# A change to a kernel

A Trainium2 kernel in raw Bass. Each change is traced through the code before it is run; then its result is given, and at the end why.

## The inputs

From the reference program:

~~~python
kernel_name = 'mk_hybrid_d1_jaxref_r8_c8e238'
~~~

The reference program's inputs, by name, type and shape:

~~~text
L0_attn_a_x: float32 [4, 512, 256]
L0_attn_a_W_Q: float32 [16, 256, 128]
L0_attn_a_W_K: float32 [16, 256, 128]
L0_attn_a_W_V: float32 [16, 256, 128]
L0_attn_a_W_O: float32 [16, 128, 256]
L0_attn_a_b_Q: float32 [16, 128]
L0_attn_a_b_K: float32 [16, 128]
L0_attn_a_b_V: float32 [16, 128]
L0_attn_a_b_O: float32 [256]
L0_attn_b_Wqa: float32 [256, 64]
L0_attn_b_Wqb: float32 [64, 3072]
L0_attn_b_Wkva: float32 [256, 128]
L0_attn_b_Wkvb: float32 [64, 4096]
L0_attn_b_Wout: float32 [2048, 256]
L0_ffn_conv_w: float32 [256, 2]
L0_ffn_Wq: float32 [256, 128]
L0_ffn_Wk: float32 [256, 128]
L0_ffn_Wv: float32 [256, 256]
L0_ffn_Wg: float32 [256, 256]
L0_ffn_router_w: float32 [16, 16, 2]
L0_ffn_Wout: float32 [256, 256]
~~~

## The kernel

This version passes the check below. Parts that the changes do not touch are left out, as marked.

~~~python
from contextlib import ExitStack
import numpy as np
import concourse.bass as bass
from concourse import mybir
F32 = mybir.dt.float32
F32R = mybir.dt.float32r
ALU = mybir.AluOpType
ACT = mybir.ActivationFunctionType
AX = mybir.AxisListType
P = 128
BATCH, SEQ, DM = 4, 512, 256
TOK = BATCH * SEQ
NT = TOK // P
TPB = SEQ // P
KT = DM // P
HEADS = 16
DH = 128
GH = 2
NG = HEADS // GH
GW = GH * DH
ROPE = 64
RANK = 64
NOPE = 128
MIX_DK, MIX_DV, MIX_H = 128, 256, 16
MIX_HDK, MIX_HDV = MIX_DK // MIX_H, MIX_DV // MIX_H
EPS = 1e-5
MASKED = -1.0e30
SCALE_A = float(DH) ** -0.5
SCALE_B = float(NOPE + ROPE) ** -0.5
MIX_LOGIT = MIX_DK + MIX_DV
MIX_K = MIX_LOGIT + 2 * MIX_H
MIX_V = MIX_K + BATCH * MIX_DK
MIX_COLS = MIX_V + MIX_DV
MIX_WORDS = KT * MIX_COLS + KT * DM
GWORDS = 2048
PAIRS = BATCH * (BATCH + 1) // 2
FIRST = [0, 4, 7, 9]
UNITS_A = NG * BATCH * GH
UNITS_B = BATCH * HEADS
PAIRS_B = UNITS_B // 2
PER_B = HEADS
MIX_ORDER = {
# ... lines 43 to 71 left out
class Tally:
    def __init__(self, sem):
        self.sem, self.value, self.told = sem, {}, 0
    def expect(self, *key):
        self.value[key] = len(self.value) + 1
    def after(self, *key):
        return self.sem, self.value[key]
    def next(self, *key):
        self.told += 1
        assert self.value[key] == self.told, (self.sem, key)
        return self.sem
class Once:
    def __init__(self, engine):
        self.engine, self.passed = engine, {}
    def wait_ge(self, sem, value):
        if self.passed.get(id(sem), 0) < value:
            self.passed[id(sem)] = value
            self.engine.wait_ge(sem, value)
def place(n):
    return n // 8, (n % 8) // 2, n % 2
def plan():
    steps, due, clock = [], [], [0]
    def do(*step):
        steps.append(step)
    def after(delay, *step):
        due.append((clock[0] + delay, step))
    def flush():
        clock[0] += 1
        now = [s for t, s in due if t <= clock[0]]
        due[:] = [(t, s) for t, s in due if t > clock[0]]
        steps.extend(now)
    def logits(which):
        do("m_logit", which)
        do("m_centre", which)
    do("stats", 0)
    do("rstd", 0, 4)
    do("a_norm", 0)
    for b in range(1, BATCH):
        do("stats", b)
    do("rstd", 4, NT)
    for f in range(KT):
        do("a_turn", 0, f)
    do("a_w0")
    for which in range(2):
        do("a_proj", 0, which)
        after(1, "a_proj_lo", 0, which)
    flush()
    todo = []
    for n in range(UNITS_A + 5):
        g, b, hh = place(n)
        if n in (0, 1, 3, 5):
            do("a_bias", (n + 1) // 2)
        if n % 8 in (1, 2, 3, 4) and g + 1 < NG:
            do("a_wsplit", g + 1, n % 8 - 1)
        if n == UNITS_A - 4:
            logits(0)
        if UNITS_A - 4 <= n < UNITS_A - 1:
# ... lines 129 to 178 left out
    do("rstd", 0, NT)
    def latent(b, part):
        if part == 0:
            do("b_norm", b)
# ... lines 183 to 195 left out
    def swapped(p):
        do("b_swap", p)
        after(1, "b_swap_sin", p)
    def query(n):
        do("b_query", n)
        after(1, "b_rotate", n)
        after(2, "b_high", n)
        after(3, "b_low", n)
    for part in range(3):
# ... lines 205 to 253 left out
def hybrid_program(nc, x, wa, ba, bo, ident, mask_tri, wqa, wqb_t, wqb_pe, wqb_sw, wkva, wkvbk_t, wkvbv_t,
                   wout_b, rope_tab, conv_w, wmix, wv_t, router, wmix_out, rot_tab, out):
    top = ExitStack()
    with top:
        def sem(name):
            return top.enter_context(nc.semaphore(name))
        def allocator(stack):
            return lambda name, shape, dt=F32: stack.enter_context(nc.sbuf_tensor(name, shape, dt))
        keep = allocator(top)
        bank = [top.enter_context(nc.psum_tensor(f"bank{i}", [P, 512], F32)) for i in range(8)]
        X = keep("X", [P, NT, DM])
# ... lines 265 to 267 left out
        mask = keep("mask", [P, SEQ])
        stats = keep("stats", [P, NT, 6])
        moments = keep("moments", [P, NT, 2])
        std = keep("std", [P, NT])
        rstd = keep("rstd", [P, NT])
        xn = keep("xn", [P, 4, DM])
        raw = keep("raw", [P, MIX_WORDS])
# ... lines 275 to 283 left out
        W_hi = al("a_W_hi", [P, 2, GWORDS], F32R)
        W_lo = al("a_W_lo", [P, 2, GWORDS], F32R)
        bias = al("a_bias", [P, 3, HEADS])
        bo_bc = al("a_bo", [P, DM])
# ... lines 288 to 334 left out
        CT = al("b_CT", [P, 2, TPB, RANK])
# ... lines 336 to 340 left out
        PT = al("b_PT", [P, 4, TPB, SEQ])
# ... lines 342 to 350 left out
        def of_op(a, z, pattern, **kw):
            return [t[:, a:z].rearrange(pattern, **kw) for t in (OP_hi, OP_lo)]
# ... lines 353 to 357 left out
        def wq(t, s): return t[:, s, 0:512].rearrange("p (k h e) -> p k h e", k=KT, h=GH)
        def wk(t, s): return t[:, s, 512:1024].rearrange("p (k h e) -> p k h e", k=KT, h=GH)
        def wv(t, s): return t[:, s, 1024:1536].rearrange("p (k n) -> p k n", k=KT)
        def wo(t, s): return t[:, s, 1536:2048].rearrange("p (h d) -> p h d", h=GH)
        def mix_cols(t, a, z):
            return t[:, 0:KT * MIX_COLS].rearrange("p (k n) -> p k n", k=KT)[:, :, a:z]
        def mix_out_w(t):
            return t[:, KT * MIX_COLS:MIX_WORDS].rearrange("p (k n) -> p k n", k=KT)
        def by_head(ap):
            return ap.rearrange("p m (h d) -> p m h d", d=MIX_HDV)
        def key_heads(ap):
            return ap.rearrange("p k (h f) -> p k h f", f=MIX_HDK)
        dma_x = [sem(f"x_loaded{b}") for b in range(BATCH)]
        dma_const = sem("masks_loaded")
        dma_small = sem("mix_tables_loaded")
        dma_mix = [sem("mix_loaded0"), sem("mix_loaded1")]
        dma_w = [sem(f"wa_loaded{g}") for g in range(NG)]
        dma_bias = sem("biases_loaded")
        dma_bw = sem("b_weights_loaded")
        dma_heads = sem("b_heads_loaded")
        dma_tabs = sem("rope_loaded")
        dma_out = sem("out_stored")
        def tally(name):
            return Tally(sem(name))
        summed, aggregated, eps_added, rooted, inverted = (
            tally(n) for n in ("stats_summed", "stats_aggregated", "eps_added", "std_rooted", "rstd_inverted"))
        scaled, xn_made, xn_turned, xt_high, xt_low = (
            tally(n) for n in ("a_scaled", "xn_made", "xn_turned", "xt_high", "xt_low"))
        w_first_high, w_scaled, w_high, w_split, o_biased = (
            tally(n) for n in ("wa_first_high", "wa_scaled", "wa_high", "wa_split", "x_biased"))
        first_norm = tally("b_first_normed")
        projected, qk_high, qk_low, v_made, v_high, v_low = (
            tally(n) for n in ("a_projected", "a_qk_high", "a_qk_low", "a_v_made", "a_v_high", "a_v_low"))
        scored, maxed, exped, inv, normed = (
            [tally(f"{t}_{n}") for t in "ab"] for n in ("scored", "maxed", "exped", "rinv", "normed"))
        turned, pt_high, pt_low = (tally(n) for n in ("a_p_turned", "a_pt_high", "a_pt_low"))
        valued, z_high, z_low, o_made, x_added = (
            tally(n) for n in ("a_valued", "a_z_high", "a_z_low", "a_o_made", "a_x_added"))
        logit_made, logit_kept, v_summed, v_mean_made, v_centred = (
            tally(n) for n in ("m_logit_made", "m_logit_kept", "m_v_summed", "m_v_mean", "m_v_centred"))
        key_parts, keys_made, mix_high, mix_split = (
# ... lines 399 to 426 left out
        STEPS = plan()
        bank_of, holder = {}, {}
        rings = {"acc": 0, "s": 0, "t": 0, "cols": 0}
        def take(who, k, freed, *key):
            bank_of[who] = (k, holder.get(k))
            holder[k] = (freed, key)
        def ring(name, banks):
            rings[name] += 1
            return banks[(rings[name] - 1) % len(banks)]
        def acc():
            return ring("acc", (5, 6, 7))
        rstd_runs = 0
        rstd_of = {}
        for at, (step, *k) in enumerate(STEPS):
# ... lines 441 to 447 left out
                    t.expect(rstd_runs)
                rstd_runs += 1
            elif step == "a_norm":
                xn_made.expect("a", *k)
            elif step == "a_turn":
                take((step, *k), acc(), xt_low, *k)
                for t in (xn_turned, xt_high, xt_low):
                    t.expect(*k)
            elif step == "a_w0":
                scaled.expect()
                w_first_high.expect()
                w_split.expect(0, 3)
            elif step == "a_bias":
                o_biased.expect(*k)
            elif step == "a_wsplit":
                if k[1] == 0:
                    w_scaled.expect(*k)
                w_high.expect(*k)
                w_split.expect(*k)
            elif step == "a_proj":
                take((step, *k), acc(), qk_low, *k)
                projected.expect(*k)
                qk_high.expect(*k)
            elif step == "a_proj_lo":
                qk_low.expect(*k)
            elif step == "a_v":
# ... lines 474 to 660 left out
        LAST_A = (UNITS_A // 2 - 1, 1)
        LAST_B = (PAIRS_B - 1, 1)
        MIX_LOADS = 64
        block = top.enter_context(nc.Block())
        @block.sync
        def _(e):
            q = Once(e)
            def load_heads(r):
                hs = slice(4 * r, 4 * r + 4)
                for rep in range(2):
                    e.dma_start(qbt[:, :, rep, :], wqb_t[:, hs, :]).then_inc(dma_heads, 16)
                e.dma_start(kbt[:, :, :], wkvbk_t[:, hs, :]).then_inc(dma_heads, 16)
                e.dma_start(vbt[:, :, :], wkvbv_t[:, hs, :]).then_inc(dma_heads, 16)
                e.dma_start(wo_b[:, :, :], wout_b[:, hs, :]).then_inc(dma_heads, 16)
                for half in range(2):
                    e.dma_start(wq_raw[64 * half:64 * half + 64, :, :], wqb_pe[:, hs, :]).then_inc(dma_heads, 16)
            def load_mix(which):
                s = dma_mix[which]
                e.dma_start(mix_cols(raw, 0, MIX_LOGIT), wmix[:, :, 0:MIX_LOGIT]).then_inc(s, 16)
                e.dma_start(mix_cols(raw, MIX_K, MIX_K + MIX_DK),
                            wmix[:, :, MIX_LOGIT:MIX_LOGIT + MIX_DK]).then_inc(s, 16)
                e.dma_start(mix_cols(raw, MIX_V, MIX_COLS), wmix[:, :, MIX_LOGIT + MIX_DK:]).then_inc(s, 16)
                e.dma_start(mix_out_w(raw), wmix_out).then_inc(s, 16)
            def load_x(b):
                e.dma_start(X[:, 4 * b:4 * b + 4, :], x_tiles[:, 4 * b:4 * b + 4, :]).then_inc(dma_x[b], 16)
            load_x(0)
            e.dma_start(ident_f[:, :], ident).then_inc(dma_const, 16)
            e.dma_start(mask[:, SEQ - P:SEQ], mask_tri).then_inc(dma_const, 16)
            e.dma_start(raw[:, 0:GWORDS], wa[0]).then_inc(dma_w[0], 16)
            e.dma_start(bias[:, :, :], ba).then_inc(dma_bias, 16)
            for b in range(1, BATCH):
                load_x(b)
            e.dma_start(bo_bc[:, :], bo.to_broadcast([P, DM])).then_inc(dma_bias, 16)
            for dst, src in ((wv_t_sb, wv_t), (router_sb, router), (conv_sb, conv_w)):
                e.dma_start(dst[:, :, :], src).then_inc(dma_small, 16)
            e.dma_start(rot_sb[:, :, :, :], rot_tab).then_inc(dma_small, 16)
            for step, *k in STEPS:
                if step == "a_w0":
                    q.wait_ge(*w_split.after(0, 3))
                    e.dma_start(raw[:, 0:GWORDS], wa[1]).then_inc(dma_w[1], 16)
                elif step == "a_wsplit" and k[1] == 3:
                    g = k[0]
                    q.wait_ge(*w_split.after(g, 3))
                    if g + 1 < NG:
                        e.dma_start(raw[:, 0:GWORDS], wa[g + 1]).then_inc(dma_w[g + 1], 16)
                    else:
                        load_mix(0)
# ... lines 708 to 725 left out
                elif step == "m_out" and k[0] == 1:
                    c = k[1]
                    for half in range(2):
                        q.wait_ge(*m_x_added.after(1, c, half))
                        for a in range(2):
                            t = 4 * (2 * half + a) + c
                            e.dma_start(out_tiles[:, t, :], X[:, t, :]).then_inc(dma_out, 16)
            e.wait_ge(dma_out, 16 * NT)
        @block.tensor
        def _(e):
            q = Once(e)
            def free_bank(*who):
                k, held = bank_of[who]
                if held:
                    q.wait_ge(*held[0].after(*held[1]))
                return k
            def three_pass(out_ap, w_hi, w_lo, x_hi, x_lo, start, stop):
                e.matmul(out_ap, w_hi, x_hi, start=start, stop=False)
                e.matmul(out_ap, w_hi, x_lo, start=False, stop=False)
                return e.matmul(out_ap, w_lo, x_hi, start=False, stop=stop)
            def turn_half(k, f):
                for j in range(4):
                    last = e.transpose(bank[k][:, j * P:(j + 1) * P], xn[:, j, f * P:(f + 1) * P], ident_f[:, :])
                return last
            def turn_probs(k, probs, n, i):
                for j in range(i + 1):
                    last = e.transpose(bank[k][:, P * j:P * j + P], probs[:, n % 2, i, P * j:P * j + P],
                                       ident_f[:, :])
                return last
            def columns(c, l, a, z, k, at=0):
                cols, s = slice(l * P, (l + 1) * P), c % 3
                for kt in range(KT):
                    last = three_pass(bank[k][:, at:at + z - a], M["C_hi"][:, s, kt, cols],
                                      M["C_lo"][:, s, kt, cols], mix_cols(OP_hi, a, z)[:, kt, :],
                                      mix_cols(OP_lo, a, z)[:, kt, :], kt == 0, kt == KT - 1)
                return last
            e.wait_ge(dma_const, 32)
            for step, *k in STEPS:
                if step == "a_turn":
                    b, f = k
                    q.wait_ge(*xn_made.after("a", b))
                    kb = free_bank(step, b, f)
                    turn_half(kb, f).then_inc(xn_turned.next(b, f), 1)
                elif step == "a_proj":
                    n, which = k
                    g, b, hh = place(n)
                    s, cols = g % 2, slice(b * SEQ, (b + 1) * SEQ)
                    view = (wq, wk)[which]
                    q.wait_ge(*w_split.after(g, 3))
                    q.wait_ge(*xt_low.after(b, 1))
                    kb = free_bank(step, n, which)
                    for kt in range(KT):
                        last = three_pass(bank[kb][:, :], view(W_hi, s)[:, kt, hh, :], view(W_lo, s)[:, kt, hh, :],
                                          XT_hi[:, kt, cols], XT_lo[:, kt, cols], kt == 0, kt == KT - 1)
                    last.then_inc(projected.next(n, which), 1)
                elif step == "a_v":
                    u, half = k
                    g, b = u // BATCH, u % BATCH
                    s = g % 2
                    q.wait_ge(*w_split.after(g, 3))
                    q.wait_ge(*xt_low.after(b, 1))
                    kb = free_bank(step, u, half)
                    for tt in range(2):
                        cols = slice(b * SEQ + (2 * half + tt) * P, b * SEQ + (2 * half + tt + 1) * P)
                        for kt in range(KT):
                            last = three_pass(bank[kb][:, tt * GW:(tt + 1) * GW], XT_hi[:, kt, cols],
                                              XT_lo[:, kt, cols], wv(W_hi, s)[:, kt, :], wv(W_lo, s)[:, kt, :],
                                              kt == 0, kt == KT - 1)
                    last.then_inc(v_made.next(u, half), 1)
# ... lines 795 to 812 left out
                    q.wait_ge(*pt_low.after(n, TPB - 1))
                    for j in range(TPB):
                        qs = slice(P * j, SEQ)
                        last = three_pass(bank[kb][:, qs], V_hi[:, u % 2, j, hs], V_lo[:, u % 2, j, hs],
                                          PT_hi[:, n % 2, j, qs], PT_lo[:, n % 2, j, qs], j == 0, j == TPB - 1)
                    last.then_inc(valued.next(n), 1)
                elif step == "a_out":
                    u, half = k
                    s = (u // BATCH) % 2
                    kb = free_bank(step, u, half)
                    q.wait_ge(*z_low.after(2 * u + 1))
                    for tt in range(2):
                        cols = slice((2 * half + tt) * P, (2 * half + tt + 1) * P)
                        for hh in range(GH):
                            last = three_pass(bank[kb][:, tt * DM:(tt + 1) * DM], Z_hi[:, u % 2, hh, cols],
                                              Z_lo[:, u % 2, hh, cols], wo(W_hi, s)[:, hh, :],
                                              wo(W_lo, s)[:, hh, :], hh == 0, hh == GH - 1)
                    last.then_inc(o_made.next(u, half), 1)
                elif step == "m_logit":
# ... lines 832 to 843 left out
                elif step == "m_begin":
                    M = mix_of[k[0]]
# ... lines 846 to 993 left out
        def _(e):
            q = Once(e)
            def copy(dst, src):
                return e.activation(dst, src, ACT.Copy)
            for at, (step, *k) in enumerate(STEPS):
# ... lines 999 to 1001 left out
                    q.wait_ge(*eps_added.after(r))
                    e.activation(std[:, a:z], std[:, a:z], ACT.Sqrt).then_inc(rooted.next(r), 1)
                elif step == "a_turn":
                    b, f = k
                    kb = bank_of[(step, b, f)][0]
                    cols = slice(b * SEQ, (b + 1) * SEQ)
                    q.wait_ge(*xn_turned.after(b, f))
                    copy(XT_hi[:, f, cols], bank[kb][:, :]).then_inc(xt_high.next(b, f), 1)
                elif step == "a_w0":
                    q.wait_ge(dma_w[0], 16)
                    q.wait_ge(*scaled.after())
                    copy(W_hi[:, 0, :], raw[:, 0:GWORDS]).then_inc(w_first_high.next(), 1)
                    q.wait_ge(dma_bias, 32)
                elif step == "a_proj":
                    n, which = k
                    g, b, hh = place(n)
                    h, dst, kb = g * GH + hh, (Q_hi, K_hi)[which], bank_of[(step, n, which)][0]
                    if n >= 2:
                        q.wait_ge(*scored[0].after(n - 2, TPB - 1))
                    q.wait_ge(*projected.after(n, which))
                    e.activation(dst[:, n % 2, :], bank[kb][:, :], ACT.Identity,
                                 bias=bias[:, which, h:h + 1]).then_inc(qk_high.next(n, which), 1)
                elif step == "a_v":
                    u, half = k
# ... lines 1026 to 1056 left out
                elif step == "a_values":
# ... lines 1058 to 1063 left out
                    e.activation(Z_hi[:, u % 2, hh, :], bank[kb][:, :], ACT.Identity,
                                 bias=bias[:, 2, h:h + 1]).then_inc(z_high.next(n), 1)
                elif step == "m_logit":
                    (w,) = k
# ... lines 1068 to 1071 left out
                elif step == "m_split":
# ... lines 1073 to 1079 left out
                    else:
                        q.wait_ge(*scored[1].after(UNITS_B - 1, TPB - 1))
                    copy(OP_hi[:, 0:MIX_WORDS], raw[:, :]).then_inc(mix_high.next(w), 1)
                elif step == "a_end":
                    q.wait_ge(*x_added.after(*LAST_A))
                    q.wait_ge(*mix_split.after(0))
                    q.wait_ge(dma_small, MIX_LOADS)
                elif step == "m_begin":
                    M = mix_of[k[0]]
# ... lines 1089 to 1105 left out
                elif step in ("m_conv0", "m_conv1"):
# ... lines 1107 to 1112 left out
                    q.wait_ge(*silued.after(w, c, f))
                    copy(M["C_hi"][:, c % 3, f, :], conv[:, f, :]).then_inc(c_high.next(w, c, f), 1)
                elif step == "m_gates":
                    w, c = k
# ... lines 1117 to 1177 left out
                elif step == "b_turn":
# ... lines 1179 to 1182 left out
                    q.wait_ge(*bxn_turned.after(b, f))
                    copy(BXT_hi[:, f, :], bank[kb][:, :]).then_inc(bxt_high.next(b, f), 1)
                elif step == "b_latent" and k[1] == 0:
                    b, j = k
# ... lines 1187 to 1189 left out
                    q.wait_ge(*lat_made.after(b, j))
                    copy(QA_hi[:, b % 2, :], bank[kb][:, :]).then_inc(qa_high.next(b), 1)
                elif step == "b_keys":
                    b, v = k
                    if b >= 2:
                        q.wait_ge(*scored[1].after(PER_B * (b - 1) - 1, TPB - 1))
                    q.wait_ge(*keys_added.after(b, v))
                    copy(KC_hi[:, b % 2, v, :], kk[:, v, :]).then_inc(kc_high.next(b, v), 1)
                elif step == "b_ct":
                    (b,) = k
# ... lines 1200 to 1206 left out
                elif step == "b_high":
# ... lines 1208 to 1210 left out
                    q.wait_ge(*q_sum.after(n))
                    copy(BQ_hi[:, n % 3, :], qr[:, n % 3, :]).then_inc(bq_high.next(n), 1)
                elif step == "b_turnp":
                    n, i = k
# ... lines 1215 to 1220 left out
                elif step == "b_values":
# ... lines 1222 to 1225 left out
                    q.wait_ge(*b_valued.after(p))
                    copy(U_hi[:, p % 2, :], bank[kb][:, :]).then_inc(u_high.next(p), 1)
                elif step == "b_end":
                    q.wait_ge(*bx_added.after(*LAST_B))
                    q.wait_ge(*mix_split.after(1))
        @block.vector
        def _(e):
            q = Once(e)
            def tile_stats(tiles, *key):
                for t in tiles:
                    last = e.bn_stats(stats[:, t, :], X[:, t, :])
                last.then_inc(summed.next(*key), 1)
                q.wait_ge(*summed.after(*key))
                for t in tiles:
                    last = e.bn_aggr(moments[:, t, :], stats[:, t, :])
                last.then_inc(aggregated.next(*key), 1)
            def normalise(j, t):
                return e.tensor_scalar(xn[:, j, :], X[:, t, :], moments[:, t, 0:1], rstd[:, t:t + 1],
                                       ALU.subtract, ALU.mult)
            def remainder(lo, src, hi):
                return e.tensor_tensor(lo, src, hi.bitcast(F32), ALU.subtract)
            def remainder_biased(lo, src, b_ap, hi):
                return e.scalar_tensor_tensor(out=lo, in0=src, scalar=b_ap, in1=hi.bitcast(F32), op0=ALU.add,
                                              op1=ALU.subtract)
            def pair_of_tiles(kb):
                return bank[kb][:, :].rearrange("p (t d) -> p t d", t=2)
            for at, (step, *k) in enumerate(STEPS):
# ... lines 1253 to 1256 left out
                elif step == "rstd":
                    a, z = k
                    r = rstd_of[at]
                    q.wait_ge(aggregated.sem, aggregated.told)
                    e.tensor_scalar(std[:, a:z], moments[:, a:z, 1], EPS, None, ALU.add).then_inc(
                        eps_added.next(r), 1)
                    q.wait_ge(*rooted.after(r))
                    e.reciprocal(rstd[:, a:z], std[:, a:z]).then_inc(inverted.next(r), 1)
                    q.wait_ge(*inverted.after(r))
                elif step == "a_norm":
                    (b,) = k
                    if b:
                        q.wait_ge(*xn_turned.after(b - 1, 1))
                    for j in range(4):
                        last = normalise(j, 4 * b + j)
                    last.then_inc(xn_made.next("a", b), 1)
                elif step == "a_turn":
                    b, f = k
                    kb = bank_of[(step, b, f)][0]
                    cols = slice(b * SEQ, (b + 1) * SEQ)
                    q.wait_ge(*xt_high.after(b, f))
                    remainder(XT_lo[:, f, cols], bank[kb][:, :], XT_hi[:, f, cols]).then_inc(xt_low.next(b, f), 1)
                elif step == "a_w0":
                    q.wait_ge(dma_const, 32)
                    q.wait_ge(*w_first_high.after())
                    remainder(W_lo[:, 0, :], raw[:, 0:GWORDS], W_hi[:, 0, :]).then_inc(w_split.next(0, 3), 1)
                    q.wait_ge(dma_bias, 32)
                    q.wait_ge(*scaled.after())
                elif step == "a_proj_lo":
                    n, which = k
                    g, b, hh = place(n)
                    h, kb = g * GH + hh, bank_of[("a_proj", n, which)][0]
                    hi, lo = ((Q_hi, Q_lo), (K_hi, K_lo))[which]
                    q.wait_ge(*qk_high.after(n, which))
                    remainder_biased(lo[:, n % 2, :], bank[kb][:, :], bias[:, which, h:h + 1],
                                     hi[:, n % 2, :]).then_inc(qk_low.next(n, which), 1)
                elif step == "a_v_lo":
                    u, half = k
                    kb, tts = bank_of[("a_v", u, half)][0], slice(2 * half, 2 * half + 2)
                    q.wait_ge(*v_high.after(u, half))
                    remainder(V_lo[:, u % 2, tts, :], bank[kb][:, :].rearrange("p (t n) -> p t n", t=2),
                              V_hi[:, u % 2, tts, :]).then_inc(v_low.next(u, half), 1)
                elif step in ("a_scores", "b_scores"):
                    n, i = k
                    w = step == "b_scores"
                    kb, cols = bank_of[(step, n, i)][0], P * (i + 1)
                    s_ap = bank[kb][:, 0:cols]
                    q.wait_ge(*scored[w].after(n, i))
                    e.tensor_tensor_reduce(s_ap, s_ap, mask[:, SEQ - cols:SEQ], -1.0, 3.0e38, ALU.add, ALU.min,
                                           (a_negmax, b_negmax)[w][:, n % 8, i:i + 1]).then_inc(
                                               maxed[w].next(n, i), 1)
                elif step in ("a_normalise", "b_normalise"):
                    n, i = k
                    w = step == "b_normalise"
                    q.wait_ge(*exped[w].after(n, i))
                    e.reciprocal((a_rinv, b_rinv)[w][:, n % 8, i:i + 1],
                                 (a_rowsum, b_rowsum)[w][:, n % 8, i:i + 1]).then_inc(inv[w].next(n, i), 1)
                elif step == "a_pt_lo":
# ... lines 1315 to 1327 left out
                elif step == "a_x":
# ... lines 1329 to 1331 left out
                    tiles = X[:, t0:t0 + 2, :]
                    q.wait_ge(*o_biased.after(b))
                    if g:
                        q.wait_ge(*x_added.after(u - BATCH, half))
                    q.wait_ge(*o_made.after(u, half))
                    e.tensor_tensor(tiles, tiles, pair_of_tiles(kb), ALU.add).then_inc(x_added.next(u, half), 1)
                    if g == NG - 1:
                        q.wait_ge(*x_added.after(u, half))
                        tile_stats((t0, t0 + 1), "a", u, half)
                elif step == "m_centre":
                    (w,) = k
                    vh = mix_cols(raw, MIX_V, MIX_COLS).rearrange("p k (h d) -> p k h d", d=MIX_HDV)
                    q.wait_ge(dma_mix[w], MIX_LOADS)
                    e.tensor_reduce(v_mean[:, :, :], vh, AX.X, ALU.add).then_inc(v_summed.next(w), 1)
                    q.wait_ge(*v_summed.after(w))
                    e.tensor_scalar(v_mean[:, :, :], v_mean[:, :, :], 1.0 / MIX_HDV, None, ALU.mult).then_inc(
                        v_mean_made.next(w), 1)
                    q.wait_ge(*v_mean_made.after(w))
# ... lines 1350 to 1358 left out
                elif step == "m_begin":
                    (w,) = k
                    M = mix_of[w]
                    (diff, first, mag, prob, cnt, rcnt, tmp, pw, var, dev, inv_dev, neg) = (
                        t[:, :, :] for t in M["small"])
                elif step == "m_norm":
                    w, c = k
                    if c == 0:
                        e.scalar_tensor_tensor(out=M["shift"][:, :], in0=moments[:, :, 0], scalar=-1.0,
                                               in1=rstd[:, :], op0=ALU.mult, op1=ALU.mult).then_inc(
                                                   shift_made.next(w), 1)
                    else:
# ... lines 1371 to 1374 left out
                elif step in ("m_conv0", "m_conv1"):
# ... lines 1376 to 1379 left out
                    e.scalar_tensor_tensor(out=conv[:, f, P:SEQ], in0=bank[kb][:, 0:SEQ - P],
                                           scalar=conv_sb[:, f, 0:1], in1=conv[:, f, P:SEQ], op0=ALU.mult,
                                           op1=ALU.add).then_inc(convolved.next(w, c, f), 1)
                elif step in ("m_qk0", "m_qk1", "m_qk2", "m_qk3"):
                    w, c = k
# ... lines 1385 to 1393 left out
                    e.tensor_tensor(M["prod"][:, FIRST[m_]:FIRST[m_] + n, :],
                                    bank[kb][:, 0:n * MIX_DK].rearrange("p (n f) -> p n f", n=n),
                                    M["qg"][:, c % 2, m_:BATCH, 0:MIX_DK], ALU.mult).then_inc(
                                        qk_made.next(w, c, m_), 1)
                elif step == "m_sums":
                    w, c = k
                    q.wait_ge(qk_made.sem, qk_made.told)
                    e.tensor_reduce(M["dots"][:, c % 2, :, :].rearrange("p n h -> p (n h)"),
                                    M["prod"][:, :, :].rearrange("p n (h f) -> p (n h) f", f=MIX_HDK),
                                    AX.X, ALU.add).then_inc(dotted.next(w, c), 1)
                elif step == "m_route":
                    w, c = k
# ... lines 1406 to 1411 left out
                    e.tensor_scalar(neg, diff, -1.0, None, ALU.mult)
                    e.tensor_scalar(first, diff, 0.0, None, ALU.is_ge).then_inc(routed.next(w, c, 1), 1)
                    q.wait_ge(*routed.after(w, c, 1))
                    e.tensor_tensor(mag, diff, neg, ALU.max).then_inc(mag_made.next(w, c), 1)
# ... lines 1416 to 1483 left out
                elif step == "m_turn":
                    w, c = k
                    for f in range(KT):
                        kb = bank_of[(step, w, c, f)][0]
                        q.wait_ge(*y_high.after(w, c, f))
                        remainder(Y_lo[:, f, :], bank[kb][:, :], Y_hi[:, f, :]).then_inc(y_low.next(w, c, f), 1)
                elif step == "m_out":
                    w, c = k
                    for half in range(2):
# ... lines 1493 to 1495 left out
                        e.tensor_tensor(tiles, tiles, bank[kb][:, :].rearrange("p (a d) -> p a d", a=2),
                                        ALU.add).then_inc(m_x_added.next(w, c, half), 1)
                    if w == 0:
                        q.wait_ge(*m_x_added.after(w, c, 1))
# ... lines 1500 to 1517 left out
                elif step == "b_turn":
                    b, f = k
                    kb = bank_of[(step, b, f)][0]
                    q.wait_ge(*bxt_high.after(b, f))
                    remainder(BXT_lo[:, f, :], bank[kb][:, :], BXT_hi[:, f, :]).then_inc(bxt_low.next(b, f), 1)
                elif step == "b_latent":
                    b, j = k
                    kb = bank_of[(step, b, j)][0]
                    if j == 0:
                        q.wait_ge(*qa_high.after(b))
                        remainder(QA_lo[:, b % 2, :], bank[kb][:, :], QA_hi[:, b % 2, :]).then_inc(
                            lat_kept.next(b, j), 1)
                    else:
# ... lines 1531 to 1534 left out
                        e.tensor_tensor(kt_[:, :] if j == 3 else kk[:, j - 1, :], bank[kb][:, :], tabs[:, j - 1, :],
                                        ALU.mult).then_inc(lat_kept.next(b, j), 1)
                elif step == "b_keys":
                    b, v = k
                    rows = slice(64, 128) if v == 0 else slice(0, 64)
                    q.wait_ge(*lat_kept.after(b, v + 1))
                    e.tensor_tensor(kk[rows, v, :], kk[rows, v, :], kt_[rows, :], ALU.add).then_inc(
                        keys_added.next(b, v), 1)
                    q.wait_ge(*kc_high.after(b, v))
                    remainder(KC_lo[:, b % 2, v, :], kk[:, v, :], KC_hi[:, b % 2, v, :]).then_inc(
                        kc_low.next(b, v), 1)
                elif step == "b_swap_sin":
# ... lines 1547 to 1550 left out
                    q.wait_ge(*swap_made.after(p))
                    e.tensor_tensor(qt[:, p % 2, :], bank[kb][:, :], tabs[:, 2, :], ALU.mult).then_inc(
                        swap_kept.next(p), 1)
                elif step == "b_rotate":
# ... lines 1555 to 1558 left out
                    q.wait_ge(*q_made.after(n))
                    e.tensor_tensor(qr[:, n % 3, :], bank[kb][:, :], tabs[:, n % 2, :], ALU.mult).then_inc(
                        q_cos.next(n), 1)
                elif step == "b_low":
                    (n,) = k
                    q.wait_ge(*bq_high.after(n))
                    remainder(BQ_lo[:, n % 3, :], qr[:, n % 3, :], BQ_hi[:, n % 3, :]).then_inc(bq_low.next(n), 1)
                elif step == "b_u_lo":
                    (p,) = k
                    kb = bank_of[("b_values", p)][0]
                    q.wait_ge(*u_high.after(p))
                    remainder(U_lo[:, p % 2, :], bank[kb][:, :], U_hi[:, p % 2, :]).then_inc(u_low.next(p), 1)
                elif step == "b_x":
                    p, half = k
# ... lines 1573 to 1577 left out
                    q.wait_ge(*bo_made.after(p, half))
                    e.tensor_tensor(tiles, tiles, pair_of_tiles(kb), ALU.add).then_inc(bx_added.next(p, half), 1)
                    if hp == 7:
                        q.wait_ge(*bx_added.after(p, half))
# ... lines 1582 to 1586 left out
        def _(e):
            q = Once(e)
            def scale_and_split(src, dst, key):
                e.tensor_scalar(src[:, :, :], src[:, :, :], SCALE_B, None, ALU.mult).then_inc(
                    pool_split.next(*key, 0 if key != ("rest",) else 2), 1)
                q.wait_ge(*pool_split.after(*key, 0 if key != ("rest",) else 2))
                e.tensor_scalar(dst, src[:, :, :], 1.0, None, ALU.mult).then_inc(
                    pool_split.next(*key, 1 if key != ("rest",) else 3), 1)
                q.wait_ge(*pool_split.after(*key, 1 if key != ("rest",) else 3))
                e.tensor_tensor(dst[64:128], src[64:128, :, :], dst[64:128].bitcast(F32), ALU.subtract).then_inc(
                    pool_split.next(*key, 2 if key != ("rest",) else 4), 1)
                q.wait_ge(*pool_split.after(*key, 2 if key != ("rest",) else 4))
            full_rows = None
            e.memset(mask[:, 0:SEQ - P], 0.0)
            e.wait_ge(dma_bias, 32)
            e.wait_ge(dma_w[0], 16)
            e.tensor_scalar(bias[:, 0, :], bias[:, 0, :], SCALE_A, None, ALU.mult)
            e.tensor_scalar(raw[:, 0:512], raw[:, 0:512], SCALE_A, None, ALU.mult).then_inc(scaled.next(), 1)
            for step, *k in STEPS:
                if step == "a_bias":
                    (b,) = k
                    tiles = X[:, 4 * b:4 * b + 4, :]
                    q.wait_ge(*xt_low.after(b, 1))
                    e.tensor_tensor(tiles, tiles, bo_bc[:, :].unsqueeze(1).to_broadcast([P, 4, DM]),
                                    ALU.add).then_inc(o_biased.next(b), 1)
                elif step == "a_wsplit":
                    g, part = k
                    s, cols = g % 2, slice(512 * part, 512 * part + 512)
                    q.wait_ge(dma_w[g], 16)
                    if g >= 2 and part < 3:
                        q.wait_ge(*v_made.after(4 * (g - 2) + 3, 1))
                    elif g >= 2:
                        q.wait_ge(*o_made.after(4 * (g - 2) + 3, 1))
                    if part == 0:
                        e.tensor_scalar(raw[:, cols], raw[:, cols], SCALE_A, None, ALU.mult).then_inc(
                            w_scaled.next(g, part), 1)
                        q.wait_ge(*w_scaled.after(g, part))
                    e.tensor_scalar(W_hi[:, s, cols], raw[:, cols], 1.0, None, ALU.mult).then_inc(
                        w_high.next(g, part), 1)
                    q.wait_ge(*w_high.after(g, part))
                    e.tensor_tensor(W_lo[:, s, cols], raw[:, cols], W_hi[:, s, cols].bitcast(F32),
                                    ALU.subtract).then_inc(w_split.next(g, part), 1)
                elif step in ("a_normalise", "b_normalise"):
                    n, i = k
                    w = step == "b_normalise"
                    if w and i == 0:
# ... lines 1633 to 1636 left out
                    e.tensor_tensor(pr, pr, (a_rinv, b_rinv)[w][:, n % 8, i:i + 1].to_broadcast([P, cols]),
                                    ALU.mult).then_inc(normed[w].next(n, i), 1)
                    full_rows = normed[w].after(n, i)
                elif step == "m_keys":
# ... lines 1641 to 1644 left out
                    def table(j, a, z):
                        return rot_sb[:, d - 1, j, a:z].unsqueeze(1).to_broadcast([P, MIX_H, z - a])
# ... lines 1647 to 1657 left out
                    q.wait_ge(*key_parts.after(w, d))
                    e.tensor_tensor(kd, kd, key_heads(k_tmp[:, :, :]), ALU.add).then_inc(keys_made.next(w, d), 1)
                    full_rows = keys_made.after(w, d)
                elif step == "m_split":
# ... lines 1662 to 1668 left out
                elif step == "m_begin":
                    (w,) = k
                    M = mix_of[w]
# ... lines 1672 to 1684 left out
                elif step == "m_products":
# ... lines 1686 to 1691 left out
                    for m_ in range(1, BATCH):
# ... lines 1693 to 1695 left out
                        e.tensor_tensor(by_head(M["ov"][:, at_:at_ + n, :]), v.unsqueeze(1).to_broadcast(shape),
                                        M["coef"][:, FIRST[m_]:FIRST[m_] + n, :].unsqueeze(3).to_broadcast(shape),
                                        ALU.mult).then_inc(weighted.next(w, c, m_), 1)
                        at_ += n
                elif step == "m_total":
# ... lines 1701 to 1704 left out
                    e.tensor_tensor(M["yy"][:, :, :], M["oo"][:, :, :], M["qg"][:, c % 2, :, MIX_DK:MIX_LOGIT],
                                    ALU.mult).then_inc(gate_done.next(w, c), 1)
                elif step == "m_scale":
                    w, c = k
# ... lines 1709 to 1711 left out
                    e.tensor_tensor(yh, yh, M["small"][10][:, :, :].rearrange("p l h -> p (l h)").unsqueeze(2)
                                    .to_broadcast([P, BATCH * MIX_H, MIX_HDV]), ALU.mult).then_inc(
                                        y_made.next(w, c), 1)
                elif step == "b_weights":
                    (r,) = k
                    if r == 0:
                        q.wait_ge(dma_bw, 64)
                        e.tensor_scalar(Wc_hi[:, :, :, :], wsrc[:, :, :, :], 1.0, None, ALU.mult).then_inc(
                            pool_split.next("rest", 0), 1)
                        q.wait_ge(*pool_split.after("rest", 0))
# ... lines 1722 to 1730 left out
                elif step == "b_rotate":
# ... lines 1732 to 1735 left out
                    q.wait_ge(*full_rows)
                    e.tensor_tensor(qr[rows, n % 3, :], qr[rows, n % 3, :], qt[rows, p % 2, :], ALU.add).then_inc(
                        q_sum.next(n), 1)
                    q.wait_ge(*q_sum.after(n))
# ... lines 1740 to 1742 left out
def kernel(**inputs):
# ... lines 1744 to 1746 left out
    def rows(a):
        return a.reshape(-1, P, a.shape[-1]).transpose(1, 0, 2)
    def group(w):
        return w.reshape(NG, GH, KT, P, DH).transpose(0, 3, 2, 1, 4).reshape(NG, P, KT * GH * DH)
# ... lines 1751 to 1800 left out
    args = [nc.dram_tensor(n, a.shape, mybir.dt.from_np(a.dtype), kind="ExternalInput").ap()
            for n, a in arrays.items()]
    out = nc.dram_tensor("out", [TOK, DM], F32, kind="ExternalOutput").ap()
# ... lines 1804 to 1807 left out
~~~

## The check

Each version is built for the chip and then run in the instruction-level simulator with its race detector on. The run must end, and the outputs must be finite and agree with the reference within bounds. A version can fail by a data race, a semaphore race, a deadlock, NaN or inf, wrong values, a read of memory that it has not written, or a refusal by the build. The simulator fills memory that was never written with NaN and refuses most reads of bytes that still belong to an earlier tile.

## Change 1, to the kernel above

~~~diff
--- before.py
+++ after.py
@@ -106,16 +106,20 @@
     do("stats", 0)
     do("rstd", 0, 4)
     do("a_norm", 0)
-    for b in range(1, BATCH):
-        do("stats", b)
-    do("rstd", 4, NT)
+    do("a_w0", 0)
     for f in range(KT):
         do("a_turn", 0, f)
-    do("a_w0")
+    do("a_w0", 1)
     for which in range(2):
         do("a_proj", 0, which)
         after(1, "a_proj_lo", 0, which)
+    do("a_w0", 2)
+    do("stats", 1)
     flush()
+    do("a_w0", 3)
+    for b in range(2, BATCH):
+        do("stats", b)
+    do("rstd", 4, NT)
     todo = []
     for n in range(UNITS_A + 5):
         g, b, hh = place(n)
@@ -372,7 +376,9 @@
         dma_small = sem("mix_tables_loaded")
         dma_mix = [sem("mix_loaded0"), sem("mix_loaded1")]
         dma_w = [sem(f"wa_loaded{g}") for g in range(NG)]
+        dma_w0 = [sem(f"wa_first_loaded{part}") for part in range(4)]
         dma_bias = sem("biases_loaded")
+        dma_bo = sem("bo_loaded")
         dma_bw = sem("b_weights_loaded")
         dma_heads = sem("b_heads_loaded")
         dma_tabs = sem("rope_loaded")
@@ -381,11 +387,13 @@
             return Tally(sem(name))
         summed, aggregated, eps_added, rooted, inverted = (
             tally(n) for n in ("stats_summed", "stats_aggregated", "eps_added", "std_rooted", "rstd_inverted"))
-        scaled, xn_made, xn_turned, xt_high, xt_low = (
-            tally(n) for n in ("a_scaled", "xn_made", "xn_turned", "xt_high", "xt_low"))
-        w_first_high, w_scaled, w_high, w_split, o_biased = (
-            tally(n) for n in ("wa_first_high", "wa_scaled", "wa_high", "wa_split", "x_biased"))
+        xn_made, xn_turned, xt_high, xt_low = (
+            tally(n) for n in ("xn_made", "xn_turned", "xt_high", "xt_low"))
+        w_first_high, w_high, w_split, o_biased = (
+            tally(n) for n in ("wa_first_high", "wa_high", "wa_split", "x_biased"))
         first_norm = tally("b_first_normed")
+        mask_zero = tally("mask_zero")
+        mask_zero.expect()
         projected, qk_high, qk_low, v_made, v_high, v_low = (
             tally(n) for n in ("a_projected", "a_qk_high", "a_qk_low", "a_v_made", "a_v_high", "a_v_low"))
         scored, maxed, exped, inv, normed = (
@@ -454,14 +462,11 @@
                 for t in (xn_turned, xt_high, xt_low):
                     t.expect(*k)
             elif step == "a_w0":
-                scaled.expect()
-                w_first_high.expect()
-                w_split.expect(0, 3)
+                w_first_high.expect(*k)
+                w_split.expect(0, *k)
             elif step == "a_bias":
                 o_biased.expect(*k)
             elif step == "a_wsplit":
-                if k[1] == 0:
-                    w_scaled.expect(*k)
                 w_high.expect(*k)
                 w_split.expect(*k)
             elif step == "a_proj":
@@ -685,17 +690,19 @@
                 e.dma_start(X[:, 4 * b:4 * b + 4, :], x_tiles[:, 4 * b:4 * b + 4, :]).then_inc(dma_x[b], 16)
             load_x(0)
             e.dma_start(ident_f[:, :], ident).then_inc(dma_const, 16)
+            for part in range(4):
+                cols = slice(512 * part, 512 * part + 512)
+                e.dma_start(raw[:, cols], wa[0][:, cols]).then_inc(dma_w0[part], 16)
+            e.dma_start(bias[:, :, :], ba).then_inc(dma_bias, 16)
             e.dma_start(mask[:, SEQ - P:SEQ], mask_tri).then_inc(dma_const, 16)
-            e.dma_start(raw[:, 0:GWORDS], wa[0]).then_inc(dma_w[0], 16)
-            e.dma_start(bias[:, :, :], ba).then_inc(dma_bias, 16)
             for b in range(1, BATCH):
                 load_x(b)
-            e.dma_start(bo_bc[:, :], bo.to_broadcast([P, DM])).then_inc(dma_bias, 16)
+            e.dma_start(bo_bc[:, :], bo.to_broadcast([P, DM])).then_inc(dma_bo, 16)
             for dst, src in ((wv_t_sb, wv_t), (router_sb, router), (conv_sb, conv_w)):
                 e.dma_start(dst[:, :, :], src).then_inc(dma_small, 16)
             e.dma_start(rot_sb[:, :, :, :], rot_tab).then_inc(dma_small, 16)
             for step, *k in STEPS:
-                if step == "a_w0":
+                if step == "a_w0" and k[0] == 3:
                     q.wait_ge(*w_split.after(0, 3))
                     e.dma_start(raw[:, 0:GWORDS], wa[1]).then_inc(dma_w[1], 16)
                 elif step == "a_wsplit" and k[1] == 3:
@@ -771,7 +778,7 @@
                     g, b, hh = place(n)
                     s, cols = g % 2, slice(b * SEQ, (b + 1) * SEQ)
                     view = (wq, wk)[which]
-                    q.wait_ge(*w_split.after(g, 3))
+                    q.wait_ge(*w_split.after(g, 3 if g else which))
                     q.wait_ge(*xt_low.after(b, 1))
                     kb = free_bank(step, n, which)
                     for kt in range(KT):
@@ -782,7 +789,7 @@
                     u, half = k
                     g, b = u // BATCH, u % BATCH
                     s = g % 2
-                    q.wait_ge(*w_split.after(g, 3))
+                    q.wait_ge(*w_split.after(g, 3 if g else 2))
                     q.wait_ge(*xt_low.after(b, 1))
                     kb = free_bank(step, u, half)
                     for tt in range(2):
@@ -819,6 +826,7 @@
                 elif step == "a_out":
                     u, half = k
                     s = (u // BATCH) % 2
+                    q.wait_ge(*w_split.after(u // BATCH, 3))
                     kb = free_bank(step, u, half)
                     q.wait_ge(*z_low.after(2 * u + 1))
                     for tt in range(2):
@@ -1008,10 +1016,12 @@
                     q.wait_ge(*xn_turned.after(b, f))
                     copy(XT_hi[:, f, cols], bank[kb][:, :]).then_inc(xt_high.next(b, f), 1)
                 elif step == "a_w0":
-                    q.wait_ge(dma_w[0], 16)
-                    q.wait_ge(*scaled.after())
-                    copy(W_hi[:, 0, :], raw[:, 0:GWORDS]).then_inc(w_first_high.next(), 1)
-                    q.wait_ge(dma_bias, 32)
+                    (part,) = k
+                    cols = slice(512 * part, 512 * part + 512)
+                    q.wait_ge(dma_w0[part], 16)
+                    copy(W_hi[:, 0, cols], raw[:, cols]).then_inc(w_first_high.next(part), 1)
+                    if part == 1:
+                        q.wait_ge(dma_bias, 16)
                 elif step == "a_proj":
                     n, which = k
                     g, b, hh = place(n)
@@ -1277,11 +1287,14 @@
                     q.wait_ge(*xt_high.after(b, f))
                     remainder(XT_lo[:, f, cols], bank[kb][:, :], XT_hi[:, f, cols]).then_inc(xt_low.next(b, f), 1)
                 elif step == "a_w0":
-                    q.wait_ge(dma_const, 32)
-                    q.wait_ge(*w_first_high.after())
-                    remainder(W_lo[:, 0, :], raw[:, 0:GWORDS], W_hi[:, 0, :]).then_inc(w_split.next(0, 3), 1)
-                    q.wait_ge(dma_bias, 32)
-                    q.wait_ge(*scaled.after())
+                    (part,) = k
+                    cols = slice(512 * part, 512 * part + 512)
+                    q.wait_ge(*w_first_high.after(part))
+                    remainder(W_lo[:, 0, cols], raw[:, cols], W_hi[:, 0, cols]).then_inc(w_split.next(0, part), 1)
+                    if part == 1:
+                        q.wait_ge(dma_const, 32)
+                        q.wait_ge(dma_bias, 16)
+                        q.wait_ge(*mask_zero.after())
                 elif step == "a_proj_lo":
                     n, which = k
                     g, b, hh = place(n)
@@ -1302,7 +1315,7 @@
                     kb, cols = bank_of[(step, n, i)][0], P * (i + 1)
                     s_ap = bank[kb][:, 0:cols]
                     q.wait_ge(*scored[w].after(n, i))
-                    e.tensor_tensor_reduce(s_ap, s_ap, mask[:, SEQ - cols:SEQ], -1.0, 3.0e38, ALU.add, ALU.min,
+                    e.tensor_tensor_reduce(s_ap, s_ap, mask[:, SEQ - cols:SEQ], (-SCALE_A, -1.0)[w], 3.0e38, ALU.add, ALU.min,
                                            (a_negmax, b_negmax)[w][:, n % 8, i:i + 1]).then_inc(
                                                maxed[w].next(n, i), 1)
                 elif step in ("a_normalise", "b_normalise"):
@@ -1597,16 +1610,13 @@
                     pool_split.next(*key, 2 if key != ("rest",) else 4), 1)
                 q.wait_ge(*pool_split.after(*key, 2 if key != ("rest",) else 4))
             full_rows = None
-            e.memset(mask[:, 0:SEQ - P], 0.0)
-            e.wait_ge(dma_bias, 32)
-            e.wait_ge(dma_w[0], 16)
-            e.tensor_scalar(bias[:, 0, :], bias[:, 0, :], SCALE_A, None, ALU.mult)
-            e.tensor_scalar(raw[:, 0:512], raw[:, 0:512], SCALE_A, None, ALU.mult).then_inc(scaled.next(), 1)
+            e.memset(mask[:, 0:SEQ - P], 0.0).then_inc(mask_zero.next(), 1)
             for step, *k in STEPS:
                 if step == "a_bias":
                     (b,) = k
                     tiles = X[:, 4 * b:4 * b + 4, :]
                     q.wait_ge(*xt_low.after(b, 1))
+                    q.wait_ge(dma_bo, 16)
                     e.tensor_tensor(tiles, tiles, bo_bc[:, :].unsqueeze(1).to_broadcast([P, 4, DM]),
                                     ALU.add).then_inc(o_biased.next(b), 1)
                 elif step == "a_wsplit":
@@ -1617,10 +1627,6 @@
                         q.wait_ge(*v_made.after(4 * (g - 2) + 3, 1))
                     elif g >= 2:
                         q.wait_ge(*o_made.after(4 * (g - 2) + 3, 1))
-                    if part == 0:
-                        e.tensor_scalar(raw[:, cols], raw[:, cols], SCALE_A, None, ALU.mult).then_inc(
-                            w_scaled.next(g, part), 1)
-                        q.wait_ge(*w_scaled.after(g, part))
                     e.tensor_scalar(W_hi[:, s, cols], raw[:, cols], 1.0, None, ALU.mult).then_inc(
                         w_high.next(g, part), 1)
                     q.wait_ge(*w_high.after(g, part))
~~~

### Trace

1. Hunks in order.
   - `plan`: `a_w0` becomes four parts, placed around the turns and first projections. `stats 1`, `stats 2..3` and `rstd 4 NT` move after the projections.
   - Semaphores: `dma_w0[0..3]`, `dma_bo` and `mask_zero` are added; `scaled` and `w_scaled` go.
   - Expectations: `w_first_high(part)`, `w_split(0, part)`.
   - Sync: wa[0] is loaded in four 512-column slices of `raw`, and the mask load comes later. `bo` signals `dma_bo`. The wa[1] load is tied to part 3.
   - Tensor: group 0 waits for part `which` in `a_proj` and part 2 in `a_v`. `a_out` gains a wait on part 3.
   - Scalar and vector: `a_w0` works per part, with waits on bias, mask and `mask_zero` at part 1.
   - Vector scores: the scale becomes -SCALE_A for path a.
   - Pool: the scaling of bias and `raw` is removed, the memset signals, and `a_bias` waits `dma_bo`.

2. Step order by hand: stats 0, rstd(0,4), a_norm 0, w0(0), turn(0,0), turn(0,1), w0(1), proj(0,0), proj(0,1), w0(2), stats 1. `flush` sets the clock to 1 and emits proj_lo(0,0) and proj_lo(0,1). Then come w0(3), stats 2, stats 3, rstd(4,16) and the loop. Both proj_lo steps were due at 0+1, so they are emitted as before. The `take` calls stay in the order turn, turn, proj, proj: banks 5, 6, 7, 5. The second projection waits `xt_low(0,0)` for bank 5, which vector gives before w0(1). No bank changes owner order.

3. `w_split` counts. Expected values are (0,0)=1, (0,1)=2, (0,2)=3, (0,3)=4, then (1,0)=5 onward, since `a_wsplit` steps come only in the loop. Vector calls `next(0, part)` in order 0..3 and is traced before Pool, so the assertion holds. Could a Pool increment meet a wait for 1..4? Pool's first one follows `q.wait_ge(dma_w[g], 16)` with g=1. That DMA is issued after `q.wait_ge(*w_split.after(0, 3))`, value 4. All four vector increments precede Pool's. The suspected semaphore race is closed by that sync line.

4. Slices against readers. `wq` is columns 0:512 (part 0), `wk` 512:1024 (part 1), `wv` 1024:1536 (part 2), `wo` 1536:2048 (part 3). proj(0,0) waits 1 and proj(0,1) waits 2. `a_v` of group 0 waits 3, and `a_out` waits `w_split.after(u // BATCH, 3)`, value 4 for u=0..3. `W_hi` comes from scalar, but vector increments `w_split(0,part)` after waiting `w_first_high(part)`, so the wait covers both writers. For g=1 the projection waits value 8, all four Pool parts. No unwritten weight is read.

5. Overwriting `raw` with wa[1]. Scalar's reads are finished at `w_first_high(part)` and vector's at `w_split`. Sync waits 4, meaning all four vector remainders are complete. The four DMAs into `raw` are each awaited by scalar through its own semaphore `dma_w0[part]`, so no mixed completions arise. Vector reads the same `raw` slice, ordered through scalar's increment. Nothing else uses `dma_w[0]` in the printed lines: Pool's `a_wsplit` starts at g=1. Closed.

6. Deadlock hunt around the first trips. Scalar: sqrt, w0(0), turn copies, w0(1), bias wait, proj(0,0), proj(0,1), w0(2), w0(3), second sqrt. Vector: stats, rstd, norm, rem(0), xt_low twice, rem(1), waits for const, bias and mask, rem(2), stats 1, proj_lo twice, rem(3), stats 2..3, rstd. Vector's rem(2) waits scalar's w0(2), which waits `projected(0,1)`. Tensor needs `w_split` 2 and `xt_low(0,1)`, both already given by vector. proj_lo needs `qk_high`, given before w0(2). The second sqrt waits eps from vector, whose rem(3) needs scalar's w0(3), issued before the sqrt. Pool's memset waits for nothing. No cycle.

7. Removed waits on bias and `bo`. `dma_bias` now has one DMA, 16 in all, matching both `q.wait_ge(dma_bias, 16)` lines. Scalar passes its wait before `bias=bias[:, which, h:h + 1]`, and vector passes its own before proj_lo. Pool's `bo_bc` read formerly rested on `dma_bias` 32; now `q.wait_ge(dma_bo, 16)` stands directly before it. X of batch b is rewritten after `xt_low(b, 1)`, behind that batch's vector stats and norm, and the first `a_bias` comes in the loop after every `stats`. Closed.

8. Mask. The triangle DMA writes columns 384:512 and the memset 0:384. Vector, the reader in the scores step, formerly inherited the memset through `scaled`. It now waits `mask_zero` and `dma_const` 32 in part 1, before any scores. The count is ident 16 + mask 16 = 32; tensor waits 32 as well. Moving the mask DMA later alters no partial wait.

9. Later weight groups. Pool part 0 formerly wrote `raw` and waited `w_scaled`. Without that write it reads only what `dma_w[g]` delivered. The split still waits `w_high` before the subtraction, as Pool needs for its own results. At g=2, slot 0 was written by scalar and vector. Parts 0..2 wait `v_made(3,1)`, and tensor had waited `w_split` 3 by then. Part 3 waits `o_made(3,1)`, behind the new wait for 4. The new `a_out` wait thus also orders this write-after-write.

10. Values. Formerly q and its bias carried SCALE_A; now scores are raw and `(-SCALE_A, -1.0)[w]` multiplies the sum. With `ALU.min` and start 3.0e38, the -1.0 must act before the reduction to give a negative maximum, so the new result is -SCALE_A*max. Masked entries become about 8.8e28, finite and below 3.0e38. If the written `s_ap` is scaled too, an exponential of negated `s_ap` plus the negative maximum is the same softmax. The exponential's lines are left out and the diff leaves them alone; the Trainium skill does not say how this reduction scales its output. The old call has a sign to be undone there, which fits a scaled output. All SCALE_A multiplications on weights are gone (group 0 and `part == 0`) and the bias one too, so no group is scaled twice. Path b keeps -1.0.

11. Late statistics. `rstd` waits `aggregated.told`, now 4 after stats 1..3, with the same expectation order. Tiles 4..15 of `std` and `rstd` do not touch tiles 0..3, and `a_norm` of later batches is issued after `rstd 4 NT`. Semaphores grow by six and shrink by two; the total has left-out lines. No SBUF tensor is added.

12. Weighing: no race, cycle or unwritten read was found. The riskiest new access is `a_out` reading the part 3 weights that the earlier tensor waits on `w_split` no longer cover; `q.wait_ge(*w_split.after(u // BATCH, 3))` covers it. The remaining doubt is the unprinted exponential paired with the -SCALE_A output. The forecast is that the version passes.

Verdict before the run: it passes the check (chance of passing: 88 in 100).

### Result

The version passed the check.

## Why change 1 passed

A near version failed with a data race:

~~~text
RaceCondition: Single-core race (core 0)
READ(a_bo) without proper synchronization with prior op WRITE(a_bo) that updates biases_loaded to 32, but this READ only waited on biases_loaded >= 0. The prior op is SDMA packets on HWDGE queue of SP (qSPDynamicHW) engines 0,1,2,3,4,5,6,7,8,9,10,11,12,13,14,15 (#11 on engine 0).
Prior Instruction I-63 :  SP DMACopy out=[dt.float32@a_bo_set:[[256, 128], [1, 256]]] in=[dt.float32@bo_set:[[0, 128], [1, 256]]] queue=qSPDynamicHW mode=Copy oob_is_err=True cce_op=AluOpType.bypass single_packet=False ant_dge_precooked=True  update:S[biases_loaded]+=16
[cut]
~~~

From that version to this one:

~~~diff
--- before.py
+++ after.py
@@ -379,4 +379,5 @@
         dma_w0 = [sem(f"wa_first_loaded{part}") for part in range(4)]
         dma_bias = sem("biases_loaded")
+        dma_bo = sem("bo_loaded")
         dma_bw = sem("b_weights_loaded")
         dma_heads = sem("b_heads_loaded")
@@ -693,9 +694,9 @@
                 cols = slice(512 * part, 512 * part + 512)
                 e.dma_start(raw[:, cols], wa[0][:, cols]).then_inc(dma_w0[part], 16)
+            e.dma_start(bias[:, :, :], ba).then_inc(dma_bias, 16)
             e.dma_start(mask[:, SEQ - P:SEQ], mask_tri).then_inc(dma_const, 16)
-            e.dma_start(bias[:, :, :], ba).then_inc(dma_bias, 16)
             for b in range(1, BATCH):
                 load_x(b)
-            e.dma_start(bo_bc[:, :], bo.to_broadcast([P, DM])).then_inc(dma_bias, 16)
+            e.dma_start(bo_bc[:, :], bo.to_broadcast([P, DM])).then_inc(dma_bo, 16)
             for dst, src in ((wv_t_sb, wv_t), (router_sb, router), (conv_sb, conv_w)):
                 e.dma_start(dst[:, :, :], src).then_inc(dma_small, 16)
@@ -1021,5 +1022,5 @@
                     copy(W_hi[:, 0, cols], raw[:, cols]).then_inc(w_first_high.next(part), 1)
                     if part == 1:
-                        q.wait_ge(dma_bias, 32)
+                        q.wait_ge(dma_bias, 16)
                 elif step == "a_proj":
                     n, which = k
@@ -1293,5 +1294,5 @@
                     if part == 1:
                         q.wait_ge(dma_const, 32)
-                        q.wait_ge(dma_bias, 32)
+                        q.wait_ge(dma_bias, 16)
                         q.wait_ge(*mask_zero.after())
                 elif step == "a_proj_lo":
@@ -1616,4 +1617,5 @@
                     tiles = X[:, 4 * b:4 * b + 4, :]
                     q.wait_ge(*xt_low.after(b, 1))
+                    q.wait_ge(dma_bo, 16)
                     e.tensor_tensor(tiles, tiles, bo_bc[:, :].unsqueeze(1).to_broadcast([P, 4, DM]),
                                     ALU.add).then_inc(o_biased.next(b), 1)
~~~

The easiest place to break is Pool's read of `bo_bc` in `a_bias`. The old kernel opened Pool's program with `e.wait_ge(dma_bias, 32)`, which covered both the `ba` and the `bo` load. Change 1 removes that block with the scaling. The only wait then left before the first read, `q.wait_ge(*xt_low.after(b, 1))`, says nothing about the load: for b = 0 vector gives that increment before its own bias wait in `a_w0` part 1.

The near version shows this gap. Its message names a READ of `a_bo` that "only waited on biases_loaded >= 0" against the SP DMACopy that raises `biases_loaded` to 32. Vector's wait for 32 stood there but did not order Pool's first read.

This version gives the load its own semaphore, `.then_inc(dma_bo, 16)`, and puts `q.wait_ge(dma_bo, 16)` directly before the add. The deciding rule is in the Trainium skill's DMA page: data has landed only once the full increment has arrived, and here Pool, the consumer, waits for it directly. With `bo` moved off `dma_bias`, that semaphore ends at 16, which vector's `q.wait_ge(dma_bias, 16)` matches.

The remaining new reads are closed too: the weight slices by `w_split` values 1 to 4, and the memset part of the mask (columns 0:384) by `mask_zero`.

On a chip. No chip run of this version is shown, and a pass in the simulator leaves that open.

The trace in hindsight. Step 7 decided it: it found that the `bo_bc` read "formerly rested on `dma_bias` 32" and named the new `dma_bo` wait, the very line whose absence the near version's message reports. Step 12 ranked `a_out` as riskiest instead; its wait for `w_split` value 4 is also sound.

Step 10 rested on left-out exponential lines and a guess that the written `s_ap` is scaled; the pass settles that the values agree within bounds, not the exact form of those lines. Step 11's order of later `a_norm` steps and its semaphore total also rest partly on left-out lines; the pass shows no fault from either in the simulator.

To carry over. When a change deletes an engine's opening block, list every wait in it and every later read on that engine that relied on one, then find a wait for each DMA's full increment before the first such read.
